# Routing the last four heads' attention outputs and inverse denominators on-chip instead of through DRAM, with the loads, semaphores and buffer reuse around it

A Trainium2 kernel in raw Bass, reviewed for correctness before it was run.

## The reference

~~~python
import numpy as np
import jax
import jax.numpy as jnp
def _softmax(x, axis=-1):
    return jax.nn.softmax(x, axis=axis)
def _gelu(x):
    return jax.nn.gelu(x, approximate=True)
def _silu(x):
    return jax.nn.silu(x)
def _sigmoid(x):
    return jax.nn.sigmoid(x)
def _layernorm(x, axis=-1, eps=1e-05):
    m = jnp.mean(x, axis=axis, keepdims=True)
    v = jnp.var(x, axis=axis, keepdims=True)
    return (x - m) / jnp.sqrt(v + eps)
def _scatter_add(tgt, idx, src, axis=0):
    return tgt.at[idx].add(src)
def _segment_sum(src, seg, n):
    return jax.ops.segment_sum(src, seg, n)
kernel_name = 'mk_sandwich_d1_jaxref_r4_0585ee'
def setup_inputs(seed: int=0):
    np.random.seed(seed)
    _w = jnp.asarray
    def _L0_attn_setup():
        import jax, jax.numpy as jnp
        import numpy as np
        B, S, D, H = (4, 512, 256, 1024)
        EPS = 1e-12
        def _linear(x, W, b):
            return x @ W.T + b
        key = jax.random.key(seed)
        ks = jax.random.split(key, 14)
        s = lambda d: 1.0 / np.sqrt(d)
        return {'x': jax.random.normal(ks[0], (B, S, D), dtype=jnp.float32), 'Wq': jax.random.normal(ks[1], (D, D), dtype=jnp.float32) * s(D), 'bq': jax.random.normal(ks[2], (D,), dtype=jnp.float32) * 0.01, 'Wk': jax.random.normal(ks[3], (D, D), dtype=jnp.float32) * s(D), 'bk': jax.random.normal(ks[4], (D,), dtype=jnp.float32) * 0.01, 'Wv': jax.random.normal(ks[5], (D, D), dtype=jnp.float32) * s(D), 'bv': jax.random.normal(ks[6], (D,), dtype=jnp.float32) * 0.01, 'W1': jax.random.normal(ks[7], (D, D), dtype=jnp.float32) * s(D), 'b1': jax.random.normal(ks[8], (D,), dtype=jnp.float32) * 0.01, 'W2': jax.random.normal(ks[9], (H, D), dtype=jnp.float32) * s(D), 'b2': jax.random.normal(ks[10], (H,), dtype=jnp.float32) * 0.01, 'W3': jax.random.normal(ks[11], (D, H), dtype=jnp.float32) * s(H), 'b3': jax.random.normal(ks[12], (D,), dtype=jnp.float32) * 0.01}
    _L0_attn_in = _L0_attn_setup()
    def _L0_ffn_setup():
        import jax, jax.numpy as jnp
        import numpy as np
        D_MODEL = 256
        N_HEADS = 16
        N_EXPERTS = 8
        TOP_K = 2
        EXPERT_HIDDEN = D_MODEL * 4 // N_EXPERTS
        def layer_norm(x, g, b, eps=1e-05):
            mu = jnp.mean(x, axis=-1, keepdims=True)
            var = jnp.var(x, axis=-1, keepdims=True)
            return (x - mu) * jax.lax.rsqrt(var + eps) * g + b
        key = jax.random.key(seed)
        ks = jax.random.split(key, 12)
        s = 1.0 / np.sqrt(D_MODEL)
        return {'x': jax.random.normal(ks[0], (2, 512, D_MODEL), dtype=jnp.float32), 'Wq': jax.random.normal(ks[1], (D_MODEL, D_MODEL), dtype=jnp.float32) * s, 'Wk': jax.random.normal(ks[2], (D_MODEL, D_MODEL), dtype=jnp.float32) * s, 'Wv': jax.random.normal(ks[3], (D_MODEL, D_MODEL), dtype=jnp.float32) * s, 'Wo': jax.random.normal(ks[4], (D_MODEL, D_MODEL), dtype=jnp.float32) * s, 'g1': jnp.ones((D_MODEL,), jnp.float32), 'b1': jnp.zeros((D_MODEL,), jnp.float32), 'g2': jnp.ones((D_MODEL,), jnp.float32), 'b2': jnp.zeros((D_MODEL,), jnp.float32), 'Wg': jax.random.normal(ks[5], (D_MODEL, N_EXPERTS), dtype=jnp.float32) * s, 'W1': jax.random.normal(ks[6], (N_EXPERTS, D_MODEL, EXPERT_HIDDEN), dtype=jnp.float32) * s, 'W2': jax.random.normal(ks[7], (N_EXPERTS, EXPERT_HIDDEN, D_MODEL), dtype=jnp.float32) * (1.0 / np.sqrt(EXPERT_HIDDEN))}
    _L0_ffn_in = _L0_ffn_setup()
    _d = {'L0_attn_x': _L0_attn_in['x'], 'L0_attn_Wq': _L0_attn_in['Wq'], 'L0_attn_bq': _L0_attn_in['bq'], 'L0_attn_Wk': _L0_attn_in['Wk'], 'L0_attn_bk': _L0_attn_in['bk'], 'L0_attn_Wv': _L0_attn_in['Wv'], 'L0_attn_bv': _L0_attn_in['bv'], 'L0_attn_W1': _L0_attn_in['W1'], 'L0_attn_b1': _L0_attn_in['b1'], 'L0_attn_W2': _L0_attn_in['W2'], 'L0_attn_b2': _L0_attn_in['b2'], 'L0_attn_W3': _L0_attn_in['W3'], 'L0_attn_b3': _L0_attn_in['b3'], 'L0_ffn_Wq': _L0_ffn_in['Wq'], 'L0_ffn_Wk': _L0_ffn_in['Wk'], 'L0_ffn_Wv': _L0_ffn_in['Wv'], 'L0_ffn_Wo': _L0_ffn_in['Wo'], 'L0_ffn_g1': _L0_ffn_in['g1'], 'L0_ffn_b1': _L0_ffn_in['b1'], 'L0_ffn_g2': _L0_ffn_in['g2'], 'L0_ffn_b2': _L0_ffn_in['b2'], 'L0_ffn_Wg': _L0_ffn_in['Wg'], 'L0_ffn_W1': _L0_ffn_in['W1'], 'L0_ffn_W2': _L0_ffn_in['W2']}
    _x0 = _d['L0_attn_x']
    _d['L0_attn_x'] = jax.random.normal(jax.random.fold_in(jax.random.key(seed), 1), (4, 1024, 256), dtype=_x0.dtype)
    del _x0
    return _d
def reference(L0_attn_x, L0_attn_Wq, L0_attn_bq, L0_attn_Wk, L0_attn_bk, L0_attn_Wv, L0_attn_bv, L0_attn_W1, L0_attn_b1, L0_attn_W2, L0_attn_b2, L0_attn_W3, L0_attn_b3, L0_ffn_Wq, L0_ffn_Wk, L0_ffn_Wv, L0_ffn_Wo, L0_ffn_g1, L0_ffn_b1, L0_ffn_g2, L0_ffn_b2, L0_ffn_Wg, L0_ffn_W1, L0_ffn_W2):
    def _L0_attn_ref(x, Wq, bq, Wk, bk, Wv, bv, W1, b1, W2, b2, W3, b3):
        import jax, jax.numpy as jnp
        import numpy as np
        B, S, D, H = (4, 512, 256, 1024)
        EPS = 1e-12
        def _linear(x, W, b):
            return x @ W.T + b
        Q = _linear(x, Wq, bq)
        K = _linear(x, Wk, bk)
        V = _linear(x, Wv, bv)
        Q = Q / jnp.maximum(jnp.linalg.norm(Q, axis=2, keepdims=True), EPS)
        K = K / jnp.maximum(jnp.linalg.norm(K, axis=2, keepdims=True), EPS)
        sim = jnp.einsum('bqd,bkd->bqk', Q, K)
        attn = jax.nn.softmax(sim, axis=2)
        out = jnp.einsum('bqk,bkd->bqd', attn, V)
        h = jax.nn.relu(_linear(out, W1, b1))
        h = jax.nn.relu(_linear(h, W2, b2))
        return _linear(h, W3, b3)
    def _L0_ffn_ref(x, Wq, Wk, Wv, Wo, g1, b1, g2, b2, Wg, W1, W2):
        import jax, jax.numpy as jnp
        import numpy as np
        D_MODEL = 256
        N_HEADS = 16
        N_EXPERTS = 8
        TOP_K = 2
        EXPERT_HIDDEN = D_MODEL * 4 // N_EXPERTS
        def layer_norm(x, g, b, eps=1e-05):
            mu = jnp.mean(x, axis=-1, keepdims=True)
            var = jnp.var(x, axis=-1, keepdims=True)
            return (x - mu) * jax.lax.rsqrt(var + eps) * g + b
        B, S, D = x.shape
        H, dk = (N_HEADS, D // N_HEADS)
        xn = layer_norm(x, g1, b1)
        q = (xn @ Wq).reshape(B, S, H, dk).transpose(0, 2, 1, 3)
        k = (xn @ Wk).reshape(B, S, H, dk).transpose(0, 2, 1, 3)
        v = (xn @ Wv).reshape(B, S, H, dk).transpose(0, 2, 1, 3)
        scores = jnp.einsum('bhqd,bhkd->bhqk', q, k) / np.sqrt(dk)
        attn = jax.nn.softmax(scores, axis=-1)
        o = jnp.einsum('bhqk,bhkd->bhqd', attn, v)
        o = o.transpose(0, 2, 1, 3).reshape(B, S, D) @ Wo
        x = x + o
        xn2 = layer_norm(x, g2, b2)
        xf = xn2.reshape(B * S, D)
        gate = xf @ Wg
        topv, topi = jax.lax.top_k(gate, TOP_K)
        probs = jax.nn.softmax(topv, axis=-1)
        cw = jnp.sum(jax.nn.one_hot(topi, N_EXPERTS, dtype=xf.dtype) * probs[..., None], axis=1)
        h = jax.nn.relu(jnp.einsum('td,edh->teh', xf, W1))
        y = jnp.einsum('teh,ehd->ted', h, W2)
        moe = jnp.einsum('ted,te->td', y, cw).reshape(B, S, D)
        return x + moe
    x = L0_attn_x
    x = x + _layernorm(_L0_attn_ref(_layernorm(x, axis=-1), L0_attn_Wq, L0_attn_bq, L0_attn_Wk, L0_attn_bk, L0_attn_Wv, L0_attn_bv, L0_attn_W1, L0_attn_b1, L0_attn_W2, L0_attn_b2, L0_attn_W3, L0_attn_b3), axis=-1)
    x = x + _layernorm(_L0_ffn_ref(_layernorm(x, axis=-1), L0_ffn_Wq, L0_ffn_Wk, L0_ffn_Wv, L0_ffn_Wo, L0_ffn_g1, L0_ffn_b1, L0_ffn_g2, L0_ffn_b2, L0_ffn_Wg, L0_ffn_W1, L0_ffn_W2), axis=-1)
    return x
_drawn_inputs = setup_inputs
def setup_inputs(seed=0):
    import zlib
    import numpy as np
    out = dict(_drawn_inputs(seed))
    spreads = {'L0_ffn_g1': (1.0, 0.2),
     'L0_ffn_b1': (0.0, 0.1),
     'L0_ffn_g2': (1.0, 0.2),
     'L0_ffn_b2': (0.0, 0.1)}
    factors = {'L0_attn_bq': 31.812, 'L0_attn_bk': 64.0}
    for name, (base, spread) in spreads.items():
        noise = np.random.default_rng([zlib.crc32(name.encode()), seed]).standard_normal(out[name].shape)
        drawn = base * np.exp(spread * noise) if base else spread * noise
        out[name] = jnp.asarray(drawn.astype(out[name].dtype))
    for name, factor in factors.items():
        out[name] = (out[name] * factor).astype(out[name].dtype)
    return out
~~~

## The kernel before

This version passed the check below.

Parts that the change does not touch are left out, as marked.

~~~python
from contextlib import ExitStack
import concourse.bass as bass
from concourse import mybir
ACT = mybir.ActivationFunctionType
ALU = mybir.AluOpType
AX = mybir.AxisListType
F32 = mybir.dt.float32
F32R = mybir.dt.float32r
BF16 = mybir.dt.bfloat16
U32 = mybir.dt.uint32
P = 128
B, S, D = 4, 1024, 256
HID = 1024
NH, DK = 16, 16
NE, EH = 8, 128
T = S // P
K = D // P
HALF = 512
C = S // HALF
TH = T // C
M2 = HID // P
LN_EPS = 1e-5
NORM_FLOOR = 1e-24
PARTS = 3
NPOS = 6
STACK = NPOS * DK
SHIFT_ROWS = 2
QUARTER = S // 4
HPI = 4
EARLY = NH - HPI
VW = 32
LAST_M = 9
class Signal:
    def __init__(self, ctx, nc, name, per, credit=0):
        self.sem, self.per, self.credit = nc.alloc_semaphore(name), per, credit
# ... lines 36 to 39 left out
class Weights:
    def __init__(self, nc, name, sources):
        self.sources = sources
        self.loaded = [nc.alloc_semaphore(f"{name}_loaded{n}") for n in range(len(sources))]
        self.hi_done = nc.alloc_semaphore(f"{name}_hi_done")
        self.lo_done = nc.alloc_semaphore(f"{name}_lo_done")
# ... lines 46 to 58 left out
class LayerNorm:
    def __init__(self, ctx, nc, name, mhalf):
        self.stats = ctx.enter_context(nc.sbuf_tensor(f"{name}_stats", [P, T, 6], F32))
        self.mean_var = ctx.enter_context(nc.sbuf_tensor(f"{name}_mean_var", [P, T, 2], F32))
        self.var_eps = ctx.enter_context(nc.sbuf_tensor(f"{name}_var_eps", [P, T], F32))
        self.rstd = ctx.enter_context(nc.sbuf_tensor(f"{name}_rstd", [P, T], F32))
        self.mhalf = mhalf
        self.stats_done = Signal(ctx, nc, f"{name}_stats_done", T)
        self.stats_seen = nc.alloc_semaphore(f"{name}_stats_seen")
        self.moments_done = Signal(ctx, nc, f"{name}_moments_done", T)
        self.eps_added = Signal(ctx, nc, f"{name}_eps_added", C)
        self.rstd_ready = Signal(ctx, nc, f"{name}_rstd_ready", C)
    def tile_stats(self, dve, b, t, src):
        dve.bn_stats(self.stats[:, t, :], src).then_inc(self.stats_done.sem, 1)
    def half_moments(self, dve, b, c):
        dve.wait_ge(self.stats_done.sem, self.stats_done.at(b, TH * c + TH))
# ... lines 75 to 85 left out
    def wait_rstd(self, eng, b, c):
        eng.wait_ge(self.rstd_ready.sem, self.rstd_ready.at(b, c + 1))
    def normalise(self, dve, t, dst, src):
        return dve.tensor_scalar(dst, src, self.mean_var[:, t, 0:1], self.rstd[:, t:t + 1],
                                 ALU.subtract, ALU.mult)
# ... lines 91 to 94 left out
def cosine_block(nc, ident, mhalf, x, x1, w_in, b_qk, b_v, b_1, b_2, b_3):
    with ExitStack() as ctx:
        def sb(name, shape, dt=F32):
            return ctx.enter_context(nc.sbuf_tensor(name, shape, dt))
# ... lines 99 to 128 left out
        banks = ctx.enter_context(nc.psum_tensor("banks", [P, 8, HALF], F32))
        X, Y = 0, 4
# ... lines 131 to 137 left out
        ident_zeroed = nc.alloc_semaphore("ident_zeroed")
        ident_ready = nc.alloc_semaphore("ident_ready")
        ln_in = LayerNorm(ctx, nc, "ln_in", mhalf)
        ln_out = LayerNorm(ctx, nc, "ln_out", mhalf)
        consts = nc.alloc_semaphore("consts_loaded")
        ones_set = nc.alloc_semaphore("v_ones_set")
# ... lines 144 to 164 left out
        NF = 2 * (T + K + M2)
# ... lines 166 to 179 left out
        CUT_P = [0, T]
# ... lines 181 to 193 left out
        def _(sp):
# ... lines 195 to 210 left out
            for dst, src in ((bqk_row[:, 0:D], b_qk[0]), (bqk_row[:, D:2 * D], b_qk[1]), (bv_row[:, 0, :], b_v),
                             (bv_row[:, 1, :], b_v), (b3_row[:, :], b_3)):
                sp.dma_start(dst, src.to_broadcast([P, D])).then_inc(consts, 16)
            sp.dma_start(b1_col[:, :], b_1).then_inc(consts, 16)
            sp.dma_start(b2_col[:, :], b_2).then_inc(consts, 16)
# ... lines 216 to 348 left out
        def _(dve):
# ... lines 350 to 385 left out
            def qk_transposed_lo(b, n):
# ... lines 387 to 390 left out
                dve.tensor_tensor(dst[1][:, k, half], banks[:, Y + n % 4, :], dst[0][:, k, half].bitcast(F32),
                                  ALU.subtract).then_inc(qkT_lo.sem, 1)
            def cut_many(b, first, tiles, dst):
                for m in tiles:
                    cut_lo(b, first + m, dst[0][:, m, :], dst[1][:, m, :])
# ... lines 396 to 638 left out
def expert_block(nc, ident, mhalf, x1, out, w_in, cols):
    with ExitStack() as ctx:
        def sb(name, shape, dt=F32):
            return ctx.enter_context(nc.sbuf_tensor(name, shape, dt))
# ... lines 643 to 655 left out
        v = sb("v_rows", [P, T, D])
        vh = sb("v_head", [P, 2, T, VW])
        f32 = sb("f32_b", [P, 2, HALF])
        q_stack = sb("q_stack", [P, HPI, S], BF16)
# ... lines 660 to 663 left out
        cw_row = probs[:, 8:16, :].rearrange("p n s -> p (n s)")
        o_out = sb("o_out", [P, 2, QUARTER])
        inv_out = sb("inv_out", [P, 2, QUARTER])
        early_den = sb("early_den", [EARLY * T, P])
        early_inv = sb("early_inv", [EARLY * T, P])
        o_num = sb("o_num", [P, K, S])
        o_inv = sb("o_inv", [P, K, S])
        xf32 = o_num[:, 0, :].rearrange("p (k s) -> p k s", k=K)
        gT = o_num[0:NE, 1, :].rearrange("p (c s) -> p c s", c=C)
        x_res = o_inv[:, :, :].rearrange("p k (t d) -> p (k t) d", d=D)
        xfT = pair("xfT", [P, K, HALF])
        maxima = sb("maxima", [P, 2, T])
# ... lines 676 to 686 left out
        gap_exp = sb("gap_exp", [P, T])
        gap_sum = sb("gap_sum", [P, T])
        share = sb("share", [P, T, 2])
        picked = sb("picked", [P, 2, TH, NE])
        weighted = sb("weighted", [P, 2, TH, NE])
        cw = sb("cw", [P, T, NE])
        cwT = sb("cwT", [TH * NE, C, P])
        banks = ctx.enter_context(nc.psum_tensor("banks_b", [P, 8, HALF], F32))
        X, Y = 0, 4
        ST, PV = 4, 6
        q_dram = nc.dram_tensor("q_parts", [B, D, NPOS, S], BF16).ap()
        k_dram = nc.dram_tensor("k_parts", [B, D, NPOS, S], BF16).ap()
        o_dram = nc.dram_tensor("o_rows", [B, NH, VW, S], F32).ap()
        inv_dram = nc.dram_tensor("inv_rows", [B, NH, S], F32).ap()
        staged = Weights(nc, "u", (
            (w_in["Uqk"], xn[:, 0:4, :].rearrange("p (k u) d -> p k (u d)", k=K), *wqk),
            (w_in["Uv"], xn[:, 4:6, :], *wv),
            (w_in["Uo"], xn[:, 6:8, :], *wo),
            (w_in["U1"], z[:, :, :].rearrange("p (k u) d -> p k (u d)", k=K), *w1),
            (w_in["U2"], probs[:, 2 * T - 4:2 * T, :].rearrange("p n (u d) -> p (n u) d", u=2), *w2)))
        WQK, WV, WO, W1, W2 = range(5)
        ln_z = LayerNorm(ctx, nc, "ln_z", mhalf)
        ln_a = LayerNorm(ctx, nc, "ln_a", mhalf)
        ln_m = LayerNorm(ctx, nc, "ln_m", mhalf)
        ln_o = LayerNorm(ctx, nc, "ln_o", mhalf)
        STEPS, STEP_GAP = 19, 6
        NST, NM, NMT = 2 * T, T + 1, NH * (T + 1)
        consts = nc.alloc_semaphore("b_consts_loaded")
        prepared = nc.alloc_semaphore("b_buffers_prepared")
        taken = {eng: nc.alloc_semaphore(f"wait_taken_{eng}") for eng in ("sp", "pool", "dve", "pe")}
# ... lines 717 to 721 left out
        f_hi = signal("f_hi", 2 * K)
        f_lo = signal("f_lo", 2 * K, 2)
        NQ = 2 * K * C
        qk_ready = signal("b_qk_ready", NQ)
# ... lines 726 to 732 left out
        v_copied = signal("v_copied", T // 2)
        vh_ready = signal("vh_ready", NH)
        stack_loaded = [signal(f"stack_loaded{n}", 2 * 16 * NH // HPI) for n in range(HPI)]
        shift_loaded = [signal(f"shift_loaded{n}", 2 * 16 * NH // HPI, 32 * (n >= HPI - 2)) for n in range(HPI)]
        max_ready = signal("max_ready", NMT)
        max_read = signal("max_read", NMT, 2)
        neg_hi_done = signal("neg_hi_done", NH, 2)
        neg_lo_done = signal("neg_lo_done", NH, 2)
        st_ready = signal("st_ready", NH * NST)
        exp_done = signal("exp_done", NH * NST, 2)
        pv_done = signal("pv_done", 4 * NH, 8)
        o_copied = signal("o_copied", NH, 2)
        o_stored = [signal(f"o_stored{n}", 16 * NH // 2, 16) for n in range(2)]
        early_loaded = signal("early_loaded", 16)
        early_inverted = signal("early_inverted", 1)
        early_stored = signal("early_stored", 16)
        inverted = signal("inverted", HPI)
        inv_stored = [signal(f"inv_stored{n}", 16 * HPI // 2, 16) for n in range(2)]
        o_loaded = signal("o_loaded", 16 * 2 * K)
        o_normed = [signal(f"o_normed{k}", C) for k in range(K)]
        oT_hi = signal("b_oT_hi", K * C)
        oT_lo = signal("b_oT_lo", K * C)
        wo_ready = signal("wo_ready", T)
        x2_done = signal("x2_done", T)
        m_normed = signal("m_normed", T)
        xfT_ready = signal("xfT_ready", 2 * K)
        xf_done = signal("xf_done", 2 * K)
        xf_hi = signal("xf_hi", 2 * K)
        xf_lo = signal("xf_lo", 2 * K)
        gT_ready = signal("gT_ready", C)
# ... lines 763 to 770 left out
        up_ready = signal("up_ready", C * NE)
        up_done = signal("up_done", C * NE, C * NE)
        up_hi = signal("up_hi", C * NE)
        up_lo = signal("up_lo", C * NE)
        down_ready = signal("down_ready", T)
        y_done = signal("y_done", T, T)
        y_normed = signal("y_normed", T)
        out_done = signal("out_done", T)
# ... lines 779 to 782 left out
        def m_index(q):
            return q if q < 2 else q + 1
        LAG = 3
        RING_0 = 2 * T + 1
        block = ctx.enter_context(nc.Block())
        @block.sync
        def _(sp):
# ... lines 790 to 793 left out
            def store_parts(b, m, which, rows):
                own = parts[rows, 2 * m + which, :, :]
                many_rows = rows.stop - rows.start
                sources = ((own, own[:, 0:2, :], own[:, 0:1, :]) if which else
                           (own[:, 0:1, :].to_broadcast([many_rows, 3, S]),
                            own[:, 1:2, :].to_broadcast([many_rows, 2, S]), own[:, 2:3, :]))
                sp.wait_ge(part3_done.sem, part3_done.at(b, (2 * m + which + 1) * C))
                for first, many, src in zip((0, 3, 5), (3, 2, 1), sources):
                    sp.dma_start((q_dram, k_dram)[which][b, P * m + rows.start:P * m + rows.stop,
                                                         first:first + many, :], src)\
                        .then_inc(parts_stored.sem, 16)
            def load_stack(b, slot, row):
                for stack, rows in ((q_stack, q_dram), (k_stack, k_dram)):
                    sp.dma_start(stack[0:STACK, slot, :], rows[b, bass.ds(row, DK), :, :]
                                 .rearrange("r a s -> (r a) s")).then_inc(stack_loaded[slot].sem, 16)
            def heads(b, i, last):
                for j in range(HPI):
                    if not last:
                        sp.wait_ge(st_ready.sem, st_ready.at(b, NST * (j + 1), i * HPI * NST))
                        sp.sem_inc(taken["sp"], 1)
                        load_stack(b, j, i * HPI * DK + (HPI + j) * DK)
                    sp.wait_ge(o_copied.sem, o_copied.at(b, j + 1, i * HPI))
                    sp.sem_inc(taken["sp"], 1)
                    sp.dma_start(o_dram[b, i * HPI + j].rearrange("d (u s) -> u d s", u=4), o_out[:, j % 2, :])\
                        .then_inc(o_stored[j % 2].sem, 16)
                    if last:
                        sp.wait_ge(inverted.sem, inverted.at(b, j + 1))
                        sp.sem_inc(taken["sp"], 1)
                        sp.dma_start(inv_dram[b, EARLY + j].rearrange("(u s) -> u s", u=4),
                                     inv_out[DK:P:VW, j % 2, :]).then_inc(inv_stored[j % 2].sem, 16)
                    if last and j == 0:
                        sp.wait_ge(early_inverted.sem, early_inverted.at(b, 1))
                        sp.sem_inc(taken["sp"], 1)
                        sp.dma_start(inv_dram[b, 0:EARLY].rearrange("h (c s) -> (h c) s", c=T), early_inv[:, :])\
                            .then_inc(early_stored.sem, 16)
                    if last and j == 1:
                        sp.wait_ge(early_stored.sem, early_stored.at(b, 16))
                        load_o(b, 0)
            def load_early_denominators(b):
                for u in range(2):
                    sp.wait_ge(o_stored[u].sem, o_stored[u].at(b, 16 * EARLY // 2))
                sp.sem_inc(taken["sp"], 1)
                sp.dma_start(early_den[:, :], o_dram[b, 0:EARLY, DK, :].rearrange("h (c s) -> h c s", c=T))\
                    .then_inc(early_loaded.sem, 16)
            def load_o(b, k):
                if k > 0:
                    for u in range(2):
                        sp.wait_ge(o_stored[u].sem, o_stored[u].at(b, 16 * NH // 2))
                        sp.wait_ge(inv_stored[u].sem, inv_stored[u].at(b, 16 * HPI // 2))
                sp.sem_inc(taken["sp"], 1)
                some = slice(NH // K * k, NH // K * (k + 1))
                sp.dma_start(o_num[:, k, :], o_dram[b, some, 0:DK, :]).then_inc(o_loaded.sem, 16)
                sp.dma_start(o_inv[:, k, :], inv_dram[b, some, :].rearrange("h (o s) -> h o s", o=1)
                             .to_broadcast([NH // K, DK, S]))\
                    .then_inc(o_loaded.sem, 16)
            def batch(b, last):
                for which in range(2):
                    store_parts(b, 0, which, slice(0, 2 * DK))
                sp.wait_ge(parts_stored.sem, parts_stored.at(b, 16 * 3 * 2))
                sp.sem_inc(taken["sp"], 1)
                for slot in range(2):
                    load_stack(b, slot, slot * DK)
                for which in range(2):
                    store_parts(b, 0, which, slice(2 * DK, P))
                for m in range(1, K):
                    for which in range(2):
                        store_parts(b, m, which, slice(0, P))
                sp.wait_ge(parts_stored.sem, parts_stored.at(b, 16 * 3 * 2 * (K + 1)))
                sp.sem_inc(taken["sp"], 1)
                for slot in range(2, HPI):
                    load_stack(b, slot, slot * DK)
                if not last:
                    sp.wait_ge(z_copied.sem, z_copied.at(b, 1))
                    sp.sem_inc(taken["sp"], 1)
                    load_x1(b + 1)
                with sp.Fori(0, NH // HPI - 1) as i:
                    heads(b, i, False)
                load_early_denominators(b)
                heads(b, NH // HPI - 1, True)
                load_o(b, 1)
                for k in range(K):
                    sp.wait_ge(o_normed[k].sem, o_normed[k].at(b, C))
                sp.dma_start(x_res, x1b[b]).then_inc(res_loaded.sem, 16)
                for c in range(C):
                    sp.wait_ge(cwT_copied.sem, cwT_copied.at(b, c + 1))
                    if c > 0:
                        sp.wait_ge(cw_spread.sem, cw_spread.at(b, c))
                    sp.dma_start(cw_row[0:1, :].rearrange("o (r p) -> o r p", p=P), cwT[:, c, :])\
                        .then_inc(cw_row_loaded.sem, 16)
                for c in range(C):
                    sp.wait_ge(out_done.sem, out_done.at(b, TH * c + TH))
                    sp.dma_start(outb[b, :, TH * c:TH * c + TH, :], xn[:, TH * c:TH * c + TH, :])\
# ... lines 886 to 899 left out
        def _(pool):
            for sig in (neg_hi_done, neg_lo_done):
                pool.sem_inc(sig.sem, sig.credit)
            pool.memset(q_stack[96:P, :, :], 0.0).then_inc(prepared, 1)
            pool.memset(k_stack[96:P, :, :], 1.0).then_inc(prepared, 1)
# ... lines 905 to 910 left out
            for slot in range(HPI - 2, HPI):
                for row in (STACK, STACK + 1):
                    pool.dma_start(q_stack[row:row + 1, slot, :].rearrange("o (t p) -> o t p", p=P),
                                   neg_hi[:, slot % 2, :]).then_inc(shift_loaded[slot].sem, 16)
            def negate_max(b, i, j, ring):
                slot = j % HPI
                pool.wait_ge(max_read.sem, max_read.at(b, ring, i * HPI * NM))
                before, turn = (slot + 2) % HPI, (j - 2) // HPI + 1
                pool.wait_ge(shift_loaded[before].sem, shift_loaded[before].at(b, 32 * turn, i * 32))
                pool.sem_inc(taken["pool"], 1)
                pool.tensor_copy(neg_hi[:, j % 2, :], neg[:, j % 2, :]).then_inc(neg_hi_done.sem, 1)
                pool.wait_ge(neg_hi_done.sem, neg_hi_done.at(b, j + 1, i * HPI))
                pool.tensor_tensor(neg_lo[:, j % 2, :], neg[:, j % 2, :], neg_hi[:, j % 2, :],
                                   ALU.subtract).then_inc(neg_lo_done.sem, 1)
                pool.wait_ge(neg_lo_done.sem, neg_lo_done.at(b, j + 1, i * HPI))
                pool.sem_inc(taken["pool"], 1)
                for row, src in ((STACK, neg_hi), (STACK + 1, neg_lo)):
                    pool.dma_start(q_stack[row:row + 1, slot, :].rearrange("o (t p) -> o t p", p=P),
                                   src[:, j % 2, :]).then_inc(shift_loaded[slot].sem, 16)
            def head_values(b, i, j):
                pool.wait_ge(pv_done.sem, pv_done.at(b, 4 * (j - 1), i * HPI * 4))
                pool.sem_inc(taken["pool"], 1)
                first = i * HPI * DK + j * DK
                pool.tensor_copy(vh[:, j % 2, :, 0:DK], v[:, :, bass.ds(first, DK)]).then_inc(vh_ready.sem, 1)
            def heads(b, i, last):
                for j in range(HPI):
                    if not (last and j == HPI - 1):
                        done = RING_0 + NM * j + (3 if not (last and j == HPI - 2) else 1)
                        negate_max(b, i, j + 1, done)
                        head_values(b, i, j + 1)
            def normalise_o(b, k, c):
                half = slice(HALF * c, HALF * c + HALF)
                pool.wait_ge(o_loaded.sem, o_loaded.at(b, 16 * 2 * (k + 1)))
                pool.tensor_tensor(o_num[:, k, half], o_num[:, k, half], o_inv[:, k, half], ALU.mult)\
                    .then_inc(o_normed[k].sem, 1)
            def batch(b, last):
                for n in range(NQ):
                    own = parts[:, n // C, :, HALF * (n % C):HALF * (n % C) + HALF]
                    pool.wait_ge(part2_done.sem, part2_done.at(b, n + 1))
                    pool.tensor_tensor(own[:, 2, :], f32[:, n % 2, :], own[:, 1, :], ALU.subtract)\
                        .then_inc(part3_done.sem, 1)
                negate_max(b, 0, 0, T + 1)
# ... lines 953 to 956 left out
                heads(b, NH // HPI - 1, True)
                if not last:
                    for c in range(C):
                        ln_z.half_rstd(pool, b + 1, c)
                for c in range(C):
                    normalise_o(b, 0, c)
                if not last:
                    for c in range(C):
                        ln_a.half_rstd(pool, b + 1, c)
                for c in range(C):
                    ln_m.half_rstd(pool, b, c)
                for c in range(C):
                    pool.wait_ge(cw_row_loaded.sem, cw_row_loaded.at(b, 16 * (c + 1)))
                    if c > 0:
                        pool.wait_ge(up_done.sem, up_done.at(b, NE * c))
                    pool.sem_inc(taken["pool"], 1)
                    pool.partition_broadcast(cw_all, cw_row[0:1, :], channels=P).then_inc(cw_spread.sem, 1)
                for c in range(C):
# ... lines 975 to 980 left out
            batch(B - 1, True)
        @block.scalar
        def _(act):
            for sig in (exp_done, o_copied, *o_stored):
                act.sem_inc(sig.sem, sig.credit)
            def exponential(b, i, j, n):
                act.wait_ge(st_ready.sem, st_ready.at(b, NST * j + n + 1, i * HPI * NST))
                if n % 4 == 0:
                    act.wait_ge(pv_done.sem, pv_done.at(b, 4 * j + n // 4 - 3, i * HPI * 4))
                act.activation(probs[:, n, :], banks[:, ST + n % 2, :], ACT.Exp).then_inc(exp_done.sem, 1)
            def copy_o(b, i, j, last):
                act.wait_ge(pv_done.sem, pv_done.at(b, 4 * (j + 1), i * HPI * 4))
                act.wait_ge(o_stored[j % 2].sem, o_stored[j % 2].at(b, 16 * (j // 2), i * 16 * HPI // 2))
                if last and j >= 2:
                    act.wait_ge(inverted.sem, inverted.at(b, j - 1))
                act.activation(o_out[:, j % 2, :], banks[:, PV + j % 2, 0:QUARTER], ACT.Copy).then_inc(o_copied.sem, 1)
            def attention_hi(b, k):
                for c in range(C):
                    half = slice(HALF * c, HALF * c + HALF)
                    act.wait_ge(o_normed[k].sem, o_normed[k].at(b, c + 1))
                    act.activation(oT[0][:, k, half], o_num[:, k, half], ACT.Copy).then_inc(oT_hi.sem, 1)
            def heads(b, i, last):
                for j in range(HPI):
                    for n in range(NST):
                        exponential(b, i, j, n)
                        if n == C * LAG and j > 0:
                            copy_o(b, i, j - 1, last)
# ... lines 1008 to 1014 left out
            def expert_hidden_hi(b, c):
                for n in range(NE * c, NE * c + NE):
                    act.wait_ge(up_done.sem, up_done.at(b, n + 1))
                    act.activation(hidden[0][:, n % NE, :], f32[:, n % 2, :], ACT.Copy).then_inc(up_hi.sem, 1)
            def x_transposed_hi(b):
                for n in range(2 * K):
                    c, k = divmod(n, K)
                    act.wait_ge(xT_ready.sem, xT_ready.at(b, n + 1))
                    act.wait_ge(f_lo.sem, f_lo.at(b, n - 1))
                    act.activation(f32[:, n % 2, :], banks[:, X + n, :], ACT.Identity, bias=col["b1"][:, k:k + 1],
                                   scale=col["g1"][:, k:k + 1]).then_inc(f_done.sem, 1)
# ... lines 1026 to 1028 left out
            def batch(b, last):
                for n in range(NQ + 1):
                    if n < NQ:
                        scale = DK ** -0.5 if n // C % 2 == 0 else 1.0
                        half = slice(HALF * (n % C), HALF * (n % C) + HALF)
                        act.wait_ge(qk_ready.sem, qk_ready.at(b, n + 1))
                        act.activation(parts[:, n // C, 0, half], banks[:, Y + n % 4, :], ACT.Copy, scale=scale)\
                            .then_inc(part1_done.sem, 1)
                    if n > 0:
                        half = slice(HALF * ((n - 1) % C), HALF * ((n - 1) % C) + HALF)
                        act.wait_ge(rest_done.sem, rest_done.at(b, n))
                        act.activation(parts[:, (n - 1) // C, 1, half], f32[:, (n - 1) % 2, :], ACT.Copy)\
                            .then_inc(part2_done.sem, 1)
                for n in range(T // 2):
                    act.wait_ge(v_ready.sem, v_ready.at(b, n + 1))
                    act.activation(v[:, 2 * n:2 * n + 2, :], banks[:, Y + n, :].rearrange("p (u d) -> p u d", u=2),
                                   ACT.Copy).then_inc(v_copied.sem, 1)
                act.wait_ge(y_done.sem, y_done.at(b, 0))
                staged.wait(act, W1)
                act.activation(z[:, :, :], z_next[:, :, :], ACT.Copy).then_inc(z_copied.sem, 1)
# ... lines 1049 to 1071 left out
                expert_hidden_hi(b, 1)
                if not last:
                    x_transposed_hi(b + 1)
            staged.cut_hi(act, WQK)
            act.wait_ge(consts, 16 * (len(cols) + 1))
            x_transposed_hi(0)
            for n in (WV, WO, W1, W2):
                staged.cut_hi(act, n)
            with act.Fori(0, B - 1) as b:
                batch(b, False)
            batch(B - 1, True)
        @block.vector
        def _(dve):
            for sig in (f_lo, max_read, up_done, y_done, *inv_stored):
                dve.sem_inc(sig.sem, sig.credit)
            dve.wait_ge(prepared, 5)
            def negated_maxima(b, i, head, done):
                step = done - 1
                dve.wait_ge(max_ready.sem, max_ready.at(b, done, i * HPI * NM))
                dve.wait_ge(neg_lo_done.sem, neg_lo_done.at(b, head - 1, i * HPI))
                dve.tensor_scalar(neg[:, head % 2, :], banks[0:T, 2 * (step % 2), 0:P], -1.0, None, ALU.mult)\
                    .then_inc(max_read.sem, 1)
            def tile_maximum(b, i, head, q, done):
                step = done - 1
                dve.wait_ge(max_ready.sem, max_ready.at(b, done, i * HPI * NM))
                dve.tensor_reduce(maxima[:, head % 2, q:q + 1], banks[:, 2 * (step % 2):2 * (step % 2) + 2, :],
                                  AX.XY, ALU.max).then_inc(max_read.sem, 1)
            def invert(b, j):
                dve.wait_ge(o_copied.sem, o_copied.at(b, EARLY + j + 1))
                dve.wait_ge(inv_stored[j % 2].sem, inv_stored[j % 2].at(b, 16 * (j // 2)))
                dve.reciprocal(inv_out[:, j % 2, :], o_out[:, j % 2, :]).then_inc(inverted.sem, 1)
            def input_moments(b):
                for c in range(C):
                    dve.wait_ge(x1_loaded[c].sem, x1_loaded[c].at(b, 16))
                    for t in range(TH * c, TH * c + TH):
                        ln_z.tile_stats(dve, b, t, z_next[:, t, :])
                    ln_z.half_moments(dve, b, c)
            def heads(b, i, last, last_batch=False):
                for j in range(HPI):
                    base, more = RING_0 + NM * j, not (last and j >= HPI - 2)
                    for q in range(T):
                        if more:
                            tile_maximum(b, i, j + 2, q, base + m_index(q) + 1)
                        if q == 4 and last and j == 1:
                            invert(b, 0)
                        if q == 6 and last and j == 0:
                            dve.wait_ge(early_loaded.sem, early_loaded.at(b, 16))
                            dve.reciprocal(early_inv[:, :], early_den[:, :]).then_inc(early_inverted.sem, 1)
                        if q == 1 and not (last and j == HPI - 1):
                            negated_maxima(b, i, j + 1, base + (3 if more else 1))
                    if last and not last_batch and j == HPI - 3:
                        input_moments(b + 1)
            def normalise_o(b, k, c):
                half = slice(HALF * c, HALF * c + HALF)
                dve.wait_ge(o_loaded.sem, o_loaded.at(b, 16 * 2 * (k + 1)))
                dve.tensor_tensor(o_num[:, k, half], o_num[:, k, half], o_inv[:, k, half], ALU.mult)\
                    .then_inc(o_normed[k].sem, 1)
            def attention_lo(b, k, c):
                half = slice(HALF * c, HALF * c + HALF)
                dve.wait_ge(oT_hi.sem, oT_hi.at(b, C * k + c + 1))
                dve.tensor_tensor(oT[1][:, k, half], o_num[:, k, half], oT[0][:, k, half].bitcast(F32),
                                  ALU.subtract).then_inc(oT_lo.sem, 1)
            def input_rows(b):
                for c in range(C):
                    ln_z.wait_rstd(dve, b, c)
                    for t in range(TH * c, TH * c + TH):
                        ln_z.normalise(dve, t, z_next[:, t, :], z_next[:, t, :]).then_inc(z_done.sem, 1)
                    for t in range(TH * c, TH * c + TH):
# ... lines 1140 to 1163 left out
            def choose_experts(b, c):
                half, done = slice(TH * c, TH * c + TH), STEPS * c
                def after(step):
                    dve.wait_ge(choose.sem, choose.at(b, done + step))
# ... lines 1168 to 1172 left out
                after(1)
                dve.sem_inc(taken["dve"], 1)
                for t in range(TH * c, TH * c + TH):
                    step(dve.max(top[:, t, :], gate[:, t, :]))
# ... lines 1177 to 1200 left out
            def expert_hidden(b, c):
                weights = cw_all.rearrange("p (t e s) -> p t e s", t=TH, e=NE)
                for n in range(NE * c, NE * c + NE):
# ... lines 1204 to 1213 left out
                    dve.scalar_tensor_tensor(
                        out=f32[:, n % 2, :].rearrange("p (t s) -> p t s", t=TH),
                        in0=banks[:, X + n % 4, :].rearrange("p (t s) -> p t s", t=TH), scalar=0.0,
                        in1=weights[:, :, e, :], op0=ALU.max, op1=ALU.mult).then_inc(up_done.sem, 1)
                    if e > 0:
                        lo(n - 1)
                lo(NE * c + NE - 1)
            def block_rows(b, tiles):
                for t in tiles:
                    dve.wait_ge(down_ready.sem, down_ready.at(b, t + 1))
                    dve.tensor_tensor(xn[:, t, :], banks[:, (X, Y)[t // TH] + t % 4, 0:D], z[:, t, :],
                                      ALU.add).then_inc(y_done.sem, 1)
                    dve.wait_ge(y_done.sem, y_done.at(b, t + 1))
                    ln_o.tile_stats(dve, b, t, xn[:, t, :])
            def block_output(b, c):
# ... lines 1229 to 1238 left out
            def x_transposed_lo(b):
                for n in range(2 * K):
# ... lines 1241 to 1243 left out
                    dve.tensor_tensor(xT[1][:, k, half], f32[:, n % 2, :], xT[0][:, k, half].bitcast(F32),
                                      ALU.subtract).then_inc(f_lo.sem, 1)
            def batch(b, last):
                for n in range(NQ):
                    scale = DK ** -0.5 if n // C % 2 == 0 else 1.0
                    if n < 2:
                        dve.wait_ge(f_lo.sem, f_lo.at(b, 2 * K))
                    else:
                        dve.wait_ge(part3_done.sem, part3_done.at(b, n - 1))
# ... lines 1253 to 1309 left out
        def _(pe):
# ... lines 1311 to 1313 left out
            def max_tile(b, i, head, q, done):
# ... lines 1315 to 1317 left out
                if done > 2:
                    pe.wait_ge(max_read.sem, max_read.at(b, done - 2, i * HPI * NM))
                for c in range(C):
                    mm = pe.matmul(banks[:, 2 * pair_of + c, :], q_stack[0:STACK, slot, P * q:P * q + P],
                                   k_stack[0:STACK, slot, HALF * c:HALF * c + HALF], start=True, stop=True)
                mm.then_inc(max_ready.sem, 1)
            def transpose_maxima(b, i, head, done, need):
                pe.wait_ge(max_read.sem, max_read.at(b, need, i * HPI * NM))
                pe.transpose(banks[0:T, 2 * ((done - 1) % 2), 0:P], maxima[:, head % 2, :], ident[:, :])\
                    .then_inc(max_ready.sem, 1)
# ... lines 1328 to 1409 left out
            def experts_up(b, c, experts):
                staged.wait(pe, W1)
                pe.wait_ge(consts, 16 * (len(cols) + 1))
                for e in experts:
# ... lines 1414 to 1418 left out
                    if e >= 4:
                        pe.wait_ge(up_done.sem, up_done.at(b, n - 3))
                    elif c > 0:
                        pe.wait_ge(y_done.sem, y_done.at(b, e + 1))
                    for k in range(K):
                        mm = three_products(pe, banks[:, X + e % 4, :], [w[:, k, EH * e:EH * e + EH] for w in w1],
                                            [m[:, k, :] for m in xfT], k == 0, k == K - 1)
                    mm.then_inc(up_ready.sem, 1)
            def experts_down(b, c):
                staged.wait(pe, W2)
                for t in range(TH * c, TH * c + TH):
                    q = t % TH
                    if c == 0:
                        pe.wait_ge(up_done.sem, up_done.at(b, NE - TH + q + 1))
                    elif q == 0:
                        pe.wait_ge(xf_done.sem, xf_done.at(b, K * C))
# ... lines 1435 to 1442 left out
            with pe.Fori(0, B) as b:
                for n in range(2 * K):
                    c, k = divmod(n, K)
                    if n == 0:
                        pe.wait_ge(up_done.sem, up_done.at(b, 0))
                    pe.wait_ge(a_normed.sem, a_normed.at(b, TH * c + TH))
                    for q in range(TH):
# ... lines 1450 to 1453 left out
                for n in range(NQ):
                    m, which, c = n // (2 * C), n // C % 2, n % C
                    if n == 0:
                        pe.wait_ge(y_done.sem, y_done.at(b, 0))
                    if n < C:
                        pe.wait_ge(f_lo.sem, f_lo.at(b, K * (n + 1)))
                    if n >= 4:
                        pe.wait_ge(rest_done.sem, rest_done.at(b, n - 3))
# ... lines 1462 to 1485 left out
                heads(b, NH // HPI - 1, True)
                pe.wait_ge(max_read.sem, max_read.at(b, NMT))
                pe.wait_ge(exp_done.sem, exp_done.at(b, NH * NST))
                pe.wait_ge(o_copied.sem, o_copied.at(b, NH))
# ... lines 1490 to 1504 left out
def build(nc, a, out):
    x = a["x"]
    x1 = nc.dram_tensor("x1_rows", [B, S, D], F32).ap()
    with ExitStack() as ctx:
        ident = ctx.enter_context(nc.sbuf_tensor("ident", [P, P], F32))
        mhalf = ctx.enter_context(nc.sbuf_tensor("minus_half", [P, 2 * T], F32))
# ... lines 1511 to 1529 left out
def kernel(**inputs):
# ... lines 1531 to 1534 left out
    aps = {n: nc.dram_tensor(f"in_{n}", v.shape, F32, kind="ExternalInput").ap() for n, v in arrays.items()}
    out = nc.dram_tensor("out", [B, S, D], F32, kind="ExternalOutput").ap()
# ... lines 1537 to 1540 left out
~~~

## The change

The numerators and inverted denominators of the last four heads no longer go out to `o_dram` and `inv_dram` and back. `move_o` copies them by SBUF-to-SBUF DMA from `o_out` and `inv_out` into the last 64 partitions of `o_num[:, 1, :]` and `o_inv[:, 1, :]`. The DRAM scratch shrinks to the twelve early heads, and both early parts are loaded together while the last heads still run. This takes a DRAM round trip off the tail of each batch's attention.

~~~diff
--- before.py
+++ after.py
@@ -695,10 +695,10 @@
         X, Y = 0, 4
         ST, PV = 4, 6
         q_dram = nc.dram_tensor("q_parts", [B, D, NPOS, S], BF16).ap()
         k_dram = nc.dram_tensor("k_parts", [B, D, NPOS, S], BF16).ap()
-        o_dram = nc.dram_tensor("o_rows", [B, NH, VW, S], F32).ap()
-        inv_dram = nc.dram_tensor("inv_rows", [B, NH, S], F32).ap()
+        o_dram = nc.dram_tensor("o_rows", [B, EARLY, VW, S], F32).ap()
+        inv_dram = nc.dram_tensor("inv_rows", [B, EARLY, S], F32).ap()
         staged = Weights(nc, "u", (
             (w_in["Uqk"], xn[:, 0:4, :].rearrange("p (k u) d -> p k (u d)", k=K), *wqk),
             (w_in["Uv"], xn[:, 4:6, :], *wv),
             (w_in["Uo"], xn[:, 6:8, :], *wo),
@@ -741,14 +741,15 @@
         st_ready = signal("st_ready", NH * NST)
         exp_done = signal("exp_done", NH * NST, 2)
         pv_done = signal("pv_done", 4 * NH, 8)
         o_copied = signal("o_copied", NH, 2)
-        o_stored = [signal(f"o_stored{n}", 16 * NH // 2, 16) for n in range(2)]
+        o_stored = [signal(f"o_stored{n}", 16 * EARLY // 2, 16) for n in range(2)]
         early_loaded = signal("early_loaded", 16)
         early_inverted = signal("early_inverted", 1)
         early_stored = signal("early_stored", 16)
         inverted = signal("inverted", HPI)
-        inv_stored = [signal(f"inv_stored{n}", 16 * HPI // 2, 16) for n in range(2)]
+        MOVES = 16 * 2 * 4
+        o_moved = [signal(f"o_moved{n}", MOVES * HPI // 2) for n in range(2)]
         o_loaded = signal("o_loaded", 16 * 2 * K)
         o_normed = [signal(f"o_normed{k}", C) for k in range(K)]
         oT_hi = signal("b_oT_hi", K * C)
         oT_lo = signal("b_oT_lo", K * C)
@@ -805,48 +806,49 @@
             def load_stack(b, slot, row):
                 for stack, rows in ((q_stack, q_dram), (k_stack, k_dram)):
                     sp.dma_start(stack[0:STACK, slot, :], rows[b, bass.ds(row, DK), :, :]
                                  .rearrange("r a s -> (r a) s")).then_inc(stack_loaded[slot].sem, 16)
+            def move_o(j, row, dst, src):
+                own = slice(P - DK * (HPI - j), P - DK * (HPI - j - 1))
+                for u in range(4):
+                    sp.dma_start(dst[own, K - 1, QUARTER * u:QUARTER * u + QUARTER],
+                                 src[VW * u + row:VW * u + row + DK, j % 2, :]).then_inc(o_moved[j % 2].sem, 16)
             def heads(b, i, last):
                 for j in range(HPI):
                     if not last:
                         sp.wait_ge(st_ready.sem, st_ready.at(b, NST * (j + 1), i * HPI * NST))
                         sp.sem_inc(taken["sp"], 1)
                         load_stack(b, j, i * HPI * DK + (HPI + j) * DK)
                     sp.wait_ge(o_copied.sem, o_copied.at(b, j + 1, i * HPI))
                     sp.sem_inc(taken["sp"], 1)
-                    sp.dma_start(o_dram[b, i * HPI + j].rearrange("d (u s) -> u d s", u=4), o_out[:, j % 2, :])\
-                        .then_inc(o_stored[j % 2].sem, 16)
-                    if last:
+                    if not last:
+                        sp.dma_start(o_dram[b, i * HPI + j].rearrange("d (u s) -> u d s", u=4), o_out[:, j % 2, :])\
+                            .then_inc(o_stored[j % 2].sem, 16)
+                    else:
+                        move_o(j, 0, o_num, o_out)
                         sp.wait_ge(inverted.sem, inverted.at(b, j + 1))
-                        sp.sem_inc(taken["sp"], 1)
-                        sp.dma_start(inv_dram[b, EARLY + j].rearrange("(u s) -> u s", u=4),
-                                     inv_out[DK:P:VW, j % 2, :]).then_inc(inv_stored[j % 2].sem, 16)
+                        move_o(j, DK, o_inv, inv_out)
                     if last and j == 0:
                         sp.wait_ge(early_inverted.sem, early_inverted.at(b, 1))
                         sp.sem_inc(taken["sp"], 1)
                         sp.dma_start(inv_dram[b, 0:EARLY].rearrange("h (c s) -> (h c) s", c=T), early_inv[:, :])\
                             .then_inc(early_stored.sem, 16)
                     if last and j == 1:
                         sp.wait_ge(early_stored.sem, early_stored.at(b, 16))
-                        load_o(b, 0)
+                        sp.sem_inc(taken["sp"], 1)
+                        load_o(b, 0, slice(0, NH // K))
+                        load_o(b, 1, slice(NH // K, EARLY))
             def load_early_denominators(b):
                 for u in range(2):
                     sp.wait_ge(o_stored[u].sem, o_stored[u].at(b, 16 * EARLY // 2))
                 sp.sem_inc(taken["sp"], 1)
                 sp.dma_start(early_den[:, :], o_dram[b, 0:EARLY, DK, :].rearrange("h (c s) -> h c s", c=T))\
                     .then_inc(early_loaded.sem, 16)
-            def load_o(b, k):
-                if k > 0:
-                    for u in range(2):
-                        sp.wait_ge(o_stored[u].sem, o_stored[u].at(b, 16 * NH // 2))
-                        sp.wait_ge(inv_stored[u].sem, inv_stored[u].at(b, 16 * HPI // 2))
-                sp.sem_inc(taken["sp"], 1)
-                some = slice(NH // K * k, NH // K * (k + 1))
-                sp.dma_start(o_num[:, k, :], o_dram[b, some, 0:DK, :]).then_inc(o_loaded.sem, 16)
-                sp.dma_start(o_inv[:, k, :], inv_dram[b, some, :].rearrange("h (o s) -> h o s", o=1)
-                             .to_broadcast([NH // K, DK, S]))\
-                    .then_inc(o_loaded.sem, 16)
+            def load_o(b, k, some):
+                own = slice(0, DK * (some.stop - some.start))
+                sp.dma_start(o_num[own, k, :], o_dram[b, some, 0:DK, :]).then_inc(o_loaded.sem, 16)
+                sp.dma_start(o_inv[own, k, :], inv_dram[b, some, :].rearrange("h (o s) -> h o s", o=1)
+                             .to_broadcast([some.stop - some.start, DK, S])).then_inc(o_loaded.sem, 16)
             def batch(b, last):
                 for which in range(2):
                     store_parts(b, 0, which, slice(0, 2 * DK))
                 sp.wait_ge(parts_stored.sem, parts_stored.at(b, 16 * 3 * 2))
@@ -869,9 +871,8 @@
                 with sp.Fori(0, NH // HPI - 1) as i:
                     heads(b, i, False)
                 load_early_denominators(b)
                 heads(b, NH // HPI - 1, True)
-                load_o(b, 1)
                 for k in range(K):
                     sp.wait_ge(o_normed[k].sem, o_normed[k].at(b, C))
                 sp.dma_start(x_res, x1b[b]).then_inc(res_loaded.sem, 16)
                 for c in range(C):
@@ -989,11 +990,12 @@
                     act.wait_ge(pv_done.sem, pv_done.at(b, 4 * j + n // 4 - 3, i * HPI * 4))
                 act.activation(probs[:, n, :], banks[:, ST + n % 2, :], ACT.Exp).then_inc(exp_done.sem, 1)
             def copy_o(b, i, j, last):
                 act.wait_ge(pv_done.sem, pv_done.at(b, 4 * (j + 1), i * HPI * 4))
-                act.wait_ge(o_stored[j % 2].sem, o_stored[j % 2].at(b, 16 * (j // 2), i * 16 * HPI // 2))
                 if last and j >= 2:
-                    act.wait_ge(inverted.sem, inverted.at(b, j - 1))
+                    act.wait_ge(o_moved[j % 2].sem, o_moved[j % 2].at(b, MOVES * (j // 2)))
+                else:
+                    act.wait_ge(o_stored[j % 2].sem, o_stored[j % 2].at(b, 16 * (j // 2), i * 16 * HPI // 2))
                 act.activation(o_out[:, j % 2, :], banks[:, PV + j % 2, 0:QUARTER], ACT.Copy).then_inc(o_copied.sem, 1)
             def attention_hi(b, k):
                 for c in range(C):
                     half = slice(HALF * c, HALF * c + HALF)
@@ -1081,9 +1083,9 @@
                 batch(b, False)
             batch(B - 1, True)
         @block.vector
         def _(dve):
-            for sig in (f_lo, max_read, up_done, y_done, *inv_stored):
+            for sig in (f_lo, max_read, up_done, y_done):
                 dve.sem_inc(sig.sem, sig.credit)
             dve.wait_ge(prepared, 5)
             def negated_maxima(b, i, head, done):
                 step = done - 1
@@ -1097,9 +1099,10 @@
                 dve.tensor_reduce(maxima[:, head % 2, q:q + 1], banks[:, 2 * (step % 2):2 * (step % 2) + 2, :],
                                   AX.XY, ALU.max).then_inc(max_read.sem, 1)
             def invert(b, j):
                 dve.wait_ge(o_copied.sem, o_copied.at(b, EARLY + j + 1))
-                dve.wait_ge(inv_stored[j % 2].sem, inv_stored[j % 2].at(b, 16 * (j // 2)))
+                if j >= 2:
+                    dve.wait_ge(o_moved[j % 2].sem, o_moved[j % 2].at(b, MOVES * (j // 2)))
                 dve.reciprocal(inv_out[:, j % 2, :], o_out[:, j % 2, :]).then_inc(inverted.sem, 1)
             def input_moments(b):
                 for c in range(C):
                     dve.wait_ge(x1_loaded[c].sem, x1_loaded[c].at(b, 16))
@@ -1123,8 +1126,11 @@
                         input_moments(b + 1)
             def normalise_o(b, k, c):
                 half = slice(HALF * c, HALF * c + HALF)
                 dve.wait_ge(o_loaded.sem, o_loaded.at(b, 16 * 2 * (k + 1)))
+                if k == K - 1:
+                    for moved in o_moved:
+                        dve.wait_ge(moved.sem, moved.at(b, MOVES * HPI // 2))
                 dve.tensor_tensor(o_num[:, k, half], o_num[:, k, half], o_inv[:, k, half], ALU.mult)\
                     .then_inc(o_normed[k].sem, 1)
             def attention_lo(b, k, c):
                 half = slice(HALF * c, HALF * c + HALF)
~~~

## The check

The check is the build for the chip, then a run in the instruction-level simulator with its race detector on. The run must end, and the outputs must be finite and agree with the reference within bounds. The ways it can end:

A. it passes
B. a data race: two accesses to the same memory (SBUF, PSUM or DRAM) that nothing orders, a PSUM bank conflict among them
C. a semaphore race: a wait that different increments can meet, or an increment or clear that is not ordered with a wait and can change what the wait sees
D. deadlock or hang: instructions wait on each other for ever, whether the build finds the cycle, the simulator stops, or the run times out
E. NaN or inf turns up in an output or on the way
F. wrong values: finite, but they differ from the reference by more than the check allows
G. a read of memory that was never written or still holds another tile's data, or an access out of bounds
H. the build refuses the kernel: no space, an operand or instruction that the hardware rules do not allow, or a check of the builder such as low-precision accumulation
I. the chip stops the program with an error

## The review, before the run

**Addressing.** For j = 0..3, `own` is partitions 64–80, 80–96, 96–112 and 112–128. That is row 16·(12+j−8) of half k = 1, so it is correct. The source rows `VW * u + row` for u = 0..3 hold one quarter of S each, matching the destination columns. `load_o(b, 1, slice(8, 12))` fills partitions 0–64, disjoint from the moves. `o_dram` is indexed by `i * HPI + j` only when not last, so at most 11. Safe.

**Inverse rows.** The move takes rows 16..31 of each 32-row group, where the old code took only row 16. It needs `vh` columns DK..VW all to be ones. The memset is not shown. The old `reciprocal` already covered all 128 rows, but the old code took only row 16 of each group from it, so its pass says nothing of the others.

**`o_stored`.** Six stores per parity per batch give 96, matching `16 * EARLY // 2`. With credit 16, the last group's j = 0, 1 waits for 16 + 96b + 96, which is every early store. Safe.

**`o_moved`.** Each head adds 8·16 = 128 and each parity gets two heads, 256 per batch. `copy_o` and `invert` at j ≥ 2 wait for 256b + 128. The moves of j = 2, 3 cannot start before that, because `o_copied` follows that wait. Every increment counted has landed before any later one of the same parity is issued, so the waits are exact.

**Reuse across batches.** The next batch's first `copy_o` no longer waits on head 14's or 15's reader by name. ACT has passed `attention_hi(b, 1)`, which needs `o_normed[1]`. DVE gives that only after `o_moved` reaches 256(b+1). `inv_out` is protected by the same wait in DVE program order. Safe.

**Aliases.** `x_res`, `xf32` and `gT` share `o_num` and `o_inv`. SP has waited for the previous batch's `out_done` before it can issue these moves, and `x_res` is loaded only after both `o_normed`. Safe.

**DRAM ordering.** Heads 8–11 are read after `load_early_denominators` waited for all early stores and after `early_stored`. Safe.

**Deadlock.** The `o_copied` dependencies and SP's wait on `inverted` keep the old shape. `o_moved` replaces `inv_stored` with no new cycle.

**`o_loaded`: least trusted.** SP now runs, with nothing between them:
`load_o(b, 0, slice(0, NH // K))`
`load_o(b, 1, slice(NH // K, EARLY))`
That is four DMAs in flight, each adding 16 to the one semaphore `o_loaded`. Pool's `normalise_o(b, 0, c)` still waits for `o_loaded.at(b, 16 * 2 * (k + 1))`, which is 64b + 32 for k = 0.

The value 32 no longer identifies the k = 0 pair. The k = 1 transfers move 64 partitions against 128, so num0 + num1, or num1 + inv1, or a mixture of per-engine increments can reach it. `o_inv[:, 0, :]` may still be arriving when Pool multiplies by it. The Trainium skill's DMA page says DMAs from one issuing engine do not complete in FIFO order, and that two in flight on one semaphore can satisfy the first one's count early.

In the old code, `load_o(b, 1)` came two heads later, behind complete `o_stored` and `inv_stored`. Those could be ordered behind Pool's wait if hidden ACT or DVE code handled k = 0 before finishing head 15. That path is not visible. The change removes those waits, and no line replaces them.

Elsewhere the kernel often uses one semaphore per independently awaited transfer: `x1_loaded[c]`, `stack_loaded[slot]`, `o_stored[n]`, `o_moved[n]`. That suggests the detector does not accept queue order. DVE's k = 1 wait for 64 is the full total and is sound. The fix is an `o_loaded` per k, as `o_normed` already has.

Pool probably reaches its wait after all four loads have landed, so simulated values would look right. The race detector is the likely first failure.

Chances: A 17%, B 8%, C 65%, D 2%, E 2%, F 2%, G 2%, H 2%, I 0%.

Forecast: C.

## The result

The version failed with a semaphore race.

~~~text
SemaphoreRace: Pool (I-3770) waits for semaphore $175 o_loaded >= 32, which can be met by SP (I-3177) (incremented it to 16), SP (I-3178) (incremented it to 32) and also by SP (I-3183) (incremented it to 48), SP (I-3188) (incremented it to 64): on hardware the wait may pass after either.
~~~

## The repair

A later version passed the same check. Against the failing version:

~~~diff
--- before.py
+++ after.py
@@ -743,19 +743,19 @@
         pv_done = signal("pv_done", 4 * NH, 8)
         o_copied = signal("o_copied", NH, 2)
         o_stored = [signal(f"o_stored{n}", 16 * EARLY // 2, 16) for n in range(2)]
         early_loaded = signal("early_loaded", 16)
         early_inverted = signal("early_inverted", 1)
         early_stored = signal("early_stored", 16)
         inverted = signal("inverted", HPI)
         MOVES = 16 * 2 * 4
         o_moved = [signal(f"o_moved{n}", MOVES * HPI // 2) for n in range(2)]
-        o_loaded = signal("o_loaded", 16 * 2 * K)
+        o_loaded = [signal(f"o_loaded{k}", 16 * 2) for k in range(K)]
         o_normed = [signal(f"o_normed{k}", C) for k in range(K)]
         oT_hi = signal("b_oT_hi", K * C)
         oT_lo = signal("b_oT_lo", K * C)
         wo_ready = signal("wo_ready", T)
         x2_done = signal("x2_done", T)
         m_normed = signal("m_normed", T)
         xfT_ready = signal("xfT_ready", 2 * K)
         xf_done = signal("xf_done", 2 * K)
         xf_hi = signal("xf_hi", 2 * K)
@@ -839,21 +839,21 @@
                         load_o(b, 1, slice(NH // K, EARLY))
             def load_early_denominators(b):
                 for u in range(2):
                     sp.wait_ge(o_stored[u].sem, o_stored[u].at(b, 16 * EARLY // 2))
                 sp.sem_inc(taken["sp"], 1)
                 sp.dma_start(early_den[:, :], o_dram[b, 0:EARLY, DK, :].rearrange("h (c s) -> h c s", c=T))\
                     .then_inc(early_loaded.sem, 16)
             def load_o(b, k, some):
                 own = slice(0, DK * (some.stop - some.start))
-                sp.dma_start(o_num[own, k, :], o_dram[b, some, 0:DK, :]).then_inc(o_loaded.sem, 16)
+                sp.dma_start(o_num[own, k, :], o_dram[b, some, 0:DK, :]).then_inc(o_loaded[k].sem, 16)
                 sp.dma_start(o_inv[own, k, :], inv_dram[b, some, :].rearrange("h (o s) -> h o s", o=1)
-                             .to_broadcast([some.stop - some.start, DK, S])).then_inc(o_loaded.sem, 16)
+                             .to_broadcast([some.stop - some.start, DK, S])).then_inc(o_loaded[k].sem, 16)
             def batch(b, last):
                 for which in range(2):
                     store_parts(b, 0, which, slice(0, 2 * DK))
                 sp.wait_ge(parts_stored.sem, parts_stored.at(b, 16 * 3 * 2))
                 sp.sem_inc(taken["sp"], 1)
                 for slot in range(2):
                     load_stack(b, slot, slot * DK)
                 for which in range(2):
                     store_parts(b, 0, which, slice(2 * DK, P))
@@ -935,19 +935,19 @@
                 pool.tensor_copy(vh[:, j % 2, :, 0:DK], v[:, :, bass.ds(first, DK)]).then_inc(vh_ready.sem, 1)
             def heads(b, i, last):
                 for j in range(HPI):
                     if not (last and j == HPI - 1):
                         done = RING_0 + NM * j + (3 if not (last and j == HPI - 2) else 1)
                         negate_max(b, i, j + 1, done)
                         head_values(b, i, j + 1)
             def normalise_o(b, k, c):
                 half = slice(HALF * c, HALF * c + HALF)
-                pool.wait_ge(o_loaded.sem, o_loaded.at(b, 16 * 2 * (k + 1)))
+                pool.wait_ge(o_loaded[k].sem, o_loaded[k].at(b, 16 * 2))
                 pool.tensor_tensor(o_num[:, k, half], o_num[:, k, half], o_inv[:, k, half], ALU.mult)\
                     .then_inc(o_normed[k].sem, 1)
             def batch(b, last):
                 for n in range(NQ):
                     own = parts[:, n // C, :, HALF * (n % C):HALF * (n % C) + HALF]
                     pool.wait_ge(part2_done.sem, part2_done.at(b, n + 1))
                     pool.tensor_tensor(own[:, 2, :], f32[:, n % 2, :], own[:, 1, :], ALU.subtract)\
                         .then_inc(part3_done.sem, 1)
                 negate_max(b, 0, 0, T + 1)
@@ -1120,19 +1120,19 @@
                         if q == 6 and last and j == 0:
                             dve.wait_ge(early_loaded.sem, early_loaded.at(b, 16))
                             dve.reciprocal(early_inv[:, :], early_den[:, :]).then_inc(early_inverted.sem, 1)
                         if q == 1 and not (last and j == HPI - 1):
                             negated_maxima(b, i, j + 1, base + (3 if more else 1))
                     if last and not last_batch and j == HPI - 3:
                         input_moments(b + 1)
             def normalise_o(b, k, c):
                 half = slice(HALF * c, HALF * c + HALF)
-                dve.wait_ge(o_loaded.sem, o_loaded.at(b, 16 * 2 * (k + 1)))
+                dve.wait_ge(o_loaded[k].sem, o_loaded[k].at(b, 16 * 2))
                 if k == K - 1:
                     for moved in o_moved:
                         dve.wait_ge(moved.sem, moved.at(b, MOVES * HPI // 2))
                 dve.tensor_tensor(o_num[:, k, half], o_num[:, k, half], o_inv[:, k, half], ALU.mult)\
                     .then_inc(o_normed[k].sem, 1)
             def attention_lo(b, k, c):
                 half = slice(HALF * c, HALF * c + HALF)
                 dve.wait_ge(oT_hi.sem, oT_hi.at(b, C * k + c + 1))
                 dve.tensor_tensor(oT[1][:, k, half], o_num[:, k, half], oT[0][:, k, half].bitcast(F32),
~~~

## Why

The fault is that four transfers share `o_loaded`, and a count of 32 is expected to name two of them. SP now issues, back to back:

`load_o(b, 0, slice(0, NH // K))`
`load_o(b, 1, slice(NH // K, EARLY))`

Each call issues two DMAs, one into `o_num` and one into `o_inv`. Each DMA ends in `.then_inc(o_loaded.sem, 16)`. Neither `load_o` nor the space between the two calls contains a wait.

Per batch the semaphore rises by 4 · 16 = 64, as `signal("o_loaded", 16 * 2 * K)` declares. Pool calls `normalise_o(b, 0, c)`, which waits for `o_loaded.at(b, 16 * 2 * (k + 1))`. With k = 0 that is 32 above the batch's base, and 32 itself in the first batch. This is the value in the message.

The author of that wait needs the two k = 0 DMAs. The count is equally met by the two k = 1 DMAs, or by one from each pair, because nothing makes the first pair finish before the second.

The tool lists four SP increments, to 16, 32, 48 and 64. These are the four `o_loaded` increments of one batch. It says the wait "may pass after either".

The previous version used the same semaphore and the same wait, and passed. There `load_o(b, 1)` came after `heads(b, NH // HPI - 1, True)`, and for k > 0 it first waited for all of `o_stored` and `inv_stored`. Something must have ordered Pool's wait ahead of those later increments. The change removed the waits and moved the call up two heads, but left the count in place.

The repair makes `o_loaded` a list, `[signal(f"o_loaded{k}", 16 * 2) for k in range(K)]`. Both DMAs of `load_o` now increment `o_loaded[k].sem`. Pool waits for `o_loaded[k].at(b, 16 * 2)`. Two DMAs of 16 make 32, so the wait needs every increment of its own pair, and the other pair cannot contribute.

The next batch cannot contribute either. SP waits for `o_normed[k]` at C for every k before it goes on, and those increments follow the `o_loaded` waits.

This is a cure, not a silencing. Pool's wait now covers every byte that its k = 0 multiplies read.

The DVE line follows from the split. Its old wait for k = 1 asked for 64, the full total, and was already sound. It still has the `o_moved` waits for the other 64 partitions.

Everything else in the change is kept in the later version that passed: the smaller DRAM tensors, `move_o`, `MOVES`, the `o_moved` waits in `copy_o` and `invert`, and the dropped `inv_stored`. None of it had to change for the check to pass.

Three things are not settled. The code that ordered the old version's Pool wait before its second load is among the lines left out. The message does not say which instruction number is which of the four DMAs. No run shows whether the values would have been wrong.

## On a chip

It can do harm: the Trainium skill's DMA page says DMAs from one engine need not complete in order, and that a shared semaphore let stale data through on trn2. By that page's rule for HWDGE, if the access patterns keep the shape the code gives them, the two k = 0 loads use 8 engines each and the two k = 1 loads use 4, so SP adds 8 + 8 + 12 + 12 = 40 at once, and 32 could be reached before any data lands. Pool would then multiply stale bytes of `o_num[:, 0, :]` and `o_inv[:, 0, :]`, if it reaches the wait while the loads are in flight; no chip run is shown.

## The review in hindsight

The review forecast C and named the waiter, the value 32, the four increments and the repair that was later made. The deciding step was to ask what the count identifies: "The value 32 no longer identifies the k = 0 pair." It then compared this with the old place of `load_o(b, 1)` and noticed that the change "removes those waits, and no line replaces them".

It also kept apart the two waits on the same semaphore. DVE's 64 is the full total and sound, while Pool's 32 is a partial count.

Two statements were guesses. "Pool probably reaches its wait after all four loads have landed" rests on no timing. The claim that the detector does not accept queue order was inferred from the kernel's habit of separate semaphores. The tool message bears it out for this wait's count, since all four increments come from SP.

## What to carry to other kernels

When a change moves a DMA earlier or drops the waits before it, list every wait on the semaphore it increments. A wait for less than the total that can be in flight does not say which transfers have landed, even when one engine issues them all. Where separately awaited groups can be in flight together, as here, a sound cure is to give each group its own semaphore, wait for its full count, and check that the group's next use cannot add to it before that wait has passed. A wait that was sound before may have depended on the ordering that was just removed.
